# adaLN transformer block with causal attention and a routed mixture of experts

A Trainium2 kernel in Tile, and a series of changes to it. Each change is traced through the code, then its result is given.

The kernel normalises and projects sixteen 512-token blocks, runs causal attention, and sends each token row to four of sixteen experts. `opening` and `prologue` leave queries, keys and values in `qd`, `kd` and `vd`; `load` fetches them per unit, and generators in `Background` queues fill the gaps on the engines. `send` scatters token rows to `xs`, and the expert loop loads weights and rows in pairs of 256-row tiles, multiplies on TensorE through eight PSUM banks, and scatters results to `yd`. `back` adds the shared expert, and `combine` joins it with the four routed results; pairs past `end` run under a `tc.If`. PE, ACT, DVE and Pool follow the printed order under `manual_schedule`, and the framework derives the waits between engines and DMAs from tile accesses and slots.

## The inputs

The reference program's inputs, by name, type and shape:

~~~text
L0_attn_x: float32 [4, 2048, 256]
L0_attn_qkv_w: float32 [256, 768]
L0_attn_qkv_b: float32 [768]
L0_attn_out_w: float32 [256, 256]
L0_attn_out_b: float32 [256]
L0_ffn_gate_w: float32 [16, 256]
L0_ffn_gate_bias: float32 [16]
L0_ffn_w1: float32 [16, 192, 256]
L0_ffn_w2: float32 [16, 256, 192]
L0_ffn_w3: float32 [16, 192, 256]
L0_ffn_ws1: float32 [192, 256]
L0_ffn_ws2: float32 [256, 192]
L0_ffn_ws3: float32 [192, 256]
L0_c: float32 [4, 256]
L0_wmod: float32 [256, 1536]
~~~

## The kernel

This version passes the check below. Parts that the changes do not touch are left out, as marked.

~~~python
from contextlib import ExitStack
import concourse.bass as bass
import concourse.tile as tile
from concourse import mybir
from concourse.masks import make_causal_mask, make_identity
from concourse._compat import with_exitstack
F32 = mybir.dt.float32
FR = mybir.dt.float32r
BF = mybir.dt.bfloat16
U32 = mybir.dt.uint32
I32 = mybir.dt.int32
AF = mybir.ActivationFunctionType
ALU = mybir.AluOpType
AX = mybir.AxisListType
P = 128
B, T, D = 4, 2048, 256
H, HD = 16, 16
NG = 4
BT = 512
HB = BT // 2
NQ = T // BT
NB = B * NQ
E, I = 16, 192
EW = 2 * 2 * I + 2 * D
N = B * T
TT = 256
TC = TT // P
PHASES = (range(NB - NQ), range(NB - NQ, NB))
ROW = D + 4 + 4 + 8
VG = 4 * (HD + 1) + 16
SCALE = HD**-0.5
EPS = 1e-5
NEG = -1e30
class Budget:
    def __init__(self):
        self.bank, self.vector, self.pool = 1, 0.0, 0.0
    def step(self, vector, pool):
        self.bank = 1
        self.vector = min(self.vector + vector, 2.0)
        self.pool = min(self.pool + pool, 2.5)
    def has(self, need):
        bank, vector, pool = need
        return bank <= self.bank and (not vector or self.vector > 0) and (not pool or self.pool > 0)
    def take(self, need):
        bank, vector, pool = need
        self.bank -= bank
        self.vector -= vector
        self.pool -= pool
class Background:
    def __init__(self, budget):
        self.queue = []
        self.budget = budget
        self.need = (0, 0, 0)
        self.pulled = 0
    def add(self, gen):
        self.queue.append(gen)
        if len(self.queue) == 1:
            self.ready()
    def ready(self):
        if self.queue:
            self.need = next(self.queue[0])
    def pull(self, n=1):
        while n > 0 and self.queue:
            self.budget.take(self.need)
            n -= 1
            self.pulled += 1
            try:
                self.need = next(self.queue[0])
            except StopIteration:
                self.queue.pop(0)
                self.ready()
    def fill(self, n=99):
        while n > 0 and self.queue and self.budget.has(self.need):
            self.pull(1)
            n -= 1
    def drain(self):
        while self.queue:
            self.pull(1)
class Phase:
    def __init__(self, blocks):
        self.blocks = blocks
        self.tokens = len(blocks) * BT
        self.region = self.tokens + TT
        self.pairs = -(-((4 * self.tokens + E * (TT - 1)) // TT) // 2)
        self.usual = -(-(4 * self.tokens + E * TT // 2) // (2 * TT))
@with_exitstack
def adaln_attention_moe(
    ctx: ExitStack,
# ... lines 89 to 103 left out
):
    nc = tc.nc
    PSUM = bass.MemoryType.PSUM
    EN = mybir.EngineType
    const = ctx.enter_context(tc.tile_pool(name="const", bufs=1))
    dram = ctx.enter_context(tc.tile_pool(name="dram", bufs=1, space=bass.MemoryType.DRAM))
    ident = const.tile([P, P], F32, name="ident")
    make_identity(nc, ident)
    mhalf = const.tile([P, 4], F32, name="mhalf")
    nc.vector.memset(mhalf, -0.5)
    cT = const.tile([P, 2, B], F32, name="cT")
    nc.sync.dma_start(cT, c)
    gwT = const.tile([P, 2, E], F32, name="gwT")
    gbias = const.tile([P, E], F32, name="gbias")
    bef = const.tile([P, E, E], F32, name="bef")
    sml = const.tile([P, 2 + len(PHASES), E], F32, name="sml")
    befb = const.tile([P, E, E], BF, name="befb")
    iota, steps = (sml[:, k, :] for k in range(2))
    iota_p = const.tile([P, 1], F32, name="iota_p")
    nc.gpsimd.iota(iota_p, [[0, 1]], base=0, channel_multiplier=1, allow_small_or_imprecise_dtypes=True)
    earlier = const.tile([P, P], BF, name="earlier")
# ... lines 125 to 129 left out
    ones = const.tile([P, P], BF, name="ones")
# ... lines 131 to 133 left out
    for k, ph in enumerate(phases):
        ph.xs = dram.tile([E * ph.region, ROW], F32, name=f"xs{k}")
        ph.yd = dram.tile([4 * ph.tokens + 2 * ph.pairs * TT, D], F32, name=f"yd{k}")
        ph.first = sml[:, 2 + k, :]
        ph.run = const.tile([P, E], F32, name=f"run{k}")
        ph.name = str(k)
    aside = const.tile([P, 2, TC], F32, name="aside")
# ... lines 141 to 144 left out
    four = const.tile([P, 4], F32, name="four")
# ... lines 146 to 148 left out
    zeros = const.tile([P, ROW], F32, name="zeros")
    mod = const.tile([P, 4, B], F32, name="mod")
    rowd = dram.tile([B, 4 * D], F32, name="rowd")
    def later_constants():
        nc.sync.dma_start(gwT, gate_w)
        nc.sync.dma_start(gbias, gate_bias.partition_broadcast(P))
        nc.sync.dma_start(bef, before.partition_broadcast(P))
        nc.sync.dma_start(sml, small.partition_broadcast(P))
        nc.vector.tensor_copy(befb, bef)
        for ph in phases:
            nc.vector.tensor_copy(ph.run, ph.first)
    x1d = [dram.tile([P, 4 * D], F32, name=f"x1d{n}") for n in range(NB)]
    hTd = [dram.tile([P, 2 * BT], F32, name=f"hTd{n}") for n in range(NB)]
    rowx = const.tile([P, NB, 4, 4], U32, name="rowx")
    between = const.tile([1, 1], F32, name="between")
    def run(gen):
        while True:
            try:
                next(gen)
            except StopIteration as end_:
                return end_.value
    def normalise(xb, pools, xn, apart=1):
        mv = pools.tile([P, 4, 2], F32, tag="mv", name="mv")
        for t in range(4):
            yield 0, 0.6, 0
            st = pools.tile([P, 6], F32, tag="bst", name="bst")
            nc.vector.bn_stats(st, xb[:, t, :])
            nc.vector.bn_aggr(mv[:, t, :], st)
        yield 0, 0.2, 1.0
        rs = pools.tile([P, 4], F32, tag="rs", name="rs")
        nc.vector.tensor_scalar_add(rs, mv[:, :, 1], EPS)
        nc.gpsimd.tensor_tensor(rs, rs, mhalf, ALU.pow)
        for _ in range(apart):
            yield 0, 0, 0
        for t in range(4):
            if t % 2 == 0:
                yield 0, 0.9, 0
            nc.vector.tensor_scalar(
                xn[:, t, :], xb[:, t, :], mv[:, t, 0:1], rs[:, t : t + 1], ALU.subtract, ALU.mult
            )
        return xn
    def transposed(rows, to, pools, psum, tag, evict):
        hT = pools.tile([P, 2, BT], F32, tag=to, name=to, bufs=1)
        for k in range(2):
            if k:
                yield 1, 0, 0
            pt = psum.tile([P, BT], F32, tag=tag, name="pt")
# ... lines 196 to 201 left out
    def route(lg, tp, apart):
        sc = tp.tile([P, 4, E], F32, tag="sc", name="sc")
# ... lines 204 to 207 left out
        sb = tp.tile([P, 4, E], F32, tag="sb", name="sb")
# ... lines 209 to 211 left out
        prs = tp.tile([P, 16, 6], F32, tag="prs", name="prs", bufs=1)
# ... lines 213 to 215 left out
        gs = tp.tile([P, 4, 4], F32, tag="gs", name="gs")
        nc.vector.tensor_reduce(gs.rearrange("p t g -> p (t g)"), prs, AX.X, ALU.max)
        yield 0, 0.8, 0
        def ranks(v, k, allowed):
# ... lines 220 to 223 left out
            gt = tp.tile(full, BF, tag=f"gt{k}", name=f"gt{k}", bufs=1)
# ... lines 225 to 227 left out
            eq = tp.tile(full, BF, tag=f"eq{k}", name=f"eq{k}", bufs=1)
# ... lines 229 to 241 left out
            rk = tp.tile([P, 4, k], F32, tag=f"rk{k}", name=f"rk{k}")
# ... lines 243 to 245 left out
        am = tp.tile([P, 4, E], BF, tag="am", name="am")
# ... lines 247 to 256 left out
        ch = tp.tile([P, 4, E], F32, tag="ch", name="ch")
        nc.vector.scalar_tensor_tensor(ch, re, 4.0, am, ALU.is_lt, ALU.mult)
        w = tp.tile([P, 4, E], F32, tag="w", name="w")
        nc.vector.tensor_mul(w, ch, sc)
        den = tp.tile([P, 4], F32, tag="den", name="den")
# ... lines 262 to 269 left out
    def send(n, xp, tp, psum, tag, apart=1):
        def wait():
            for _ in range(apart):
                yield 0, 0, 0
        ph = phase_of[n]
        yield 0, 0, 0
        row = xp.tile([P, 4, ROW], F32, tag="xs", name="row")
        xb = row[:, :, :D]
        nc.sync.dma_start(xb, x1d[n].rearrange("p (t d) -> p t d", d=D))
        if modbs[1] != n // NQ:
            modbs[1] = n // NQ
            modb = tp.tile([P, 2, D], F32, tag="modb", name="modb", bufs=1)
# ... lines 282 to 296 left out
        def evict(to, pt, k):
            nc.scalar.copy(to, pt)
# ... lines 299 to 302 left out
        lg = psum.tile([P, 4, E], F32, tag=tag, name="lg")
# ... lines 304 to 314 left out
        chb = tp.tile([P, 4, E], BF, tag="chb", name="chb")
# ... lines 316 to 318 left out
        pk = psum.tile([P, 5, E], F32, tag=tag, name="pk")
# ... lines 320 to 334 left out
        pos = tp.tile([P, 4, E], F32, tag="pos", name="pos")
# ... lines 336 to 339 left out
        sel = tp.tile(full, F32, tag="sel", name="sel", bufs=1)
# ... lines 341 to 348 left out
        for of, to in (
            (pos.unsqueeze(2).to_broadcast(full), None),
            (w.unsqueeze(2).to_broadcast(full), row[:, :, D + 4 : D + 8]),
            (iotas, row[:, :, D : D + 4]),
        ):
            yield 0, 1.0, 0
            each = tp.tile(full, F32, tag="each", name="each", bufs=1)
            nc.vector.tensor_mul(each, sel, of)
            if to is None:
                got = tp.tile([P, 4, 4], F32, tag="got", name="got", bufs=1)
                nc.vector.tensor_reduce(got, each, AX.X, ALU.add)
                nc.vector.tensor_copy(rowx[:, n], got)
            else:
                nc.vector.tensor_reduce(to, each, AX.X, ALU.add)
        nc.vector.tensor_scalar_add(
            row[:, :, D + 8 :],
            four.unsqueeze(2).to_broadcast([P, 4, 8]),
            4.0 * (n - ph.blocks[0]) * BT,
        )
        yield 0, 0, 0
        for t in range(4):
            for j in range(4):
                yield 0, 0, 1.1
                s_ = nc.gpsimd.indirect_dma_start(
                    out=ph.xs[:, :],
                    out_offset=bass.IndirectOffsetOnAxis(ap=rowx[:, n, t, j : j + 1], axis=0),
                    in_=row[:, t, :],
                    in_offset=None,
                )
                group = "rows" + ph.name
# ... lines 379 to 381 left out
    tabs = ctx.enter_context(tc.tile_pool(name="tabs", bufs=1))
    beyond = tabs.tile([P, 1], F32, name="beyond")
    beyondi = tabs.tile([P, 1], I32, name="beyondi")
    def find_tiles(ph):
        pairs = ph.pairs
        def small_tile(name, shape):
            return tabs.tile(shape, F32, tag=name, name=name)
# ... lines 389 to 456 left out
        tabi = tabs.tile([P, 2, 3], I32, tag="tabi", name="tabi")
        nc.vector.tensor_copy(tabi, tab)
        tabd = dram.tile([pairs, 6], I32, name="tabd" + ph.name)
        nc.sync.dma_start(tabd, tabi[:pairs].rearrange("p c k -> p (c k)"))
        ph.table = tabs.tile([P, pairs, 2, 3], I32, name="table" + ph.name)
# ... lines 462 to 468 left out
        ph.whose = tabs.tile([P, pairs, 2], F32, name="whose" + ph.name)
        nc.vector.tensor_copy(ph.whose, ph.table[:, :, :, 2])
    qd = [dram.tile([2 * NG * P, BT], F32, name=f"qd{n}") for n in range(NB)]
    kd = [dram.tile([2 * NG * P, BT], F32, name=f"kd{n}") for n in range(NB)]
    vd = [dram.tile([P, NG, 4, VG], F32, name=f"vd{n}") for n in range(NB)]
    with ExitStack() as actx:
        acst = actx.enter_context(tc.tile_pool(name="acst", bufs=1))
        kvp = actx.enter_context(tc.tile_pool(name="kv", bufs=3))
        xp = actx.enter_context(tc.tile_pool(name="xa", bufs=1))
        tp = actx.enter_context(tc.tile_pool(name="ta", bufs=2))
        ep = actx.enter_context(tc.tile_pool(name="ea", bufs=4))
        psp = actx.enter_context(tc.tile_pool(name="ps", bufs=3, space=PSUM))
        pop = actx.enter_context(tc.tile_pool(name="po", bufs=1, space=PSUM))
        wps = actx.enter_context(tc.tile_pool(name="wps", bufs=1, space=PSUM))
        actx.enter_context(tc.manual_schedule(engines={EN.PE, EN.Activation, EN.DVE, EN.Pool}))
        idb = acst.tile([P, P], BF, name="idb")
        nc.vector.tensor_copy(idb, ident)
        mask = acst.tile([P, 4, P], BF, name="mask")
# ... lines 487 to 489 left out
        pick = acst.tile([P, P], BF, name="pick")
# ... lines 491 to 494 left out
        for n in range(2):
            t_ = acst.tile([P, 4, 4, 2 + NQ], F32, name=f"mparts{n}")
            nc.gpsimd.memset(t_, NEG)
            mparts.append(t_)
            t_ = acst.tile([P, 4, P], BF, name=f"mb{n}")
            nc.gpsimd.memset(t_, 0.0)
            mbs.append(t_)
        wqkv = acst.tile([P, 2, 3 * D], F32, name="wqkv")
        bqkv = acst.tile([P, 3 * D], F32, name="bqkv")
        rp = acst.tile([P, T // P, 2, 2, HD // 2], F32, name="rp")
        wo = acst.tile([P, 2, D], F32, name="wo")
        ob = acst.tile([P, D], F32, name="ob")
        def values(t_):
            vh = t_[:, :, :, : 4 * (HD + 1)].rearrange("p g t (h e) -> p g t h e", e=HD + 1)
            nc.gpsimd.memset(t_, 0.0)
            for g in range(NG):
                nc.gpsimd.memset(vh[:, g, :, :, 0:1], 1.0)
            return t_, vh
        va_new, vh = values(acst.tile([P, NG, 4, VG], F32, name="va"))
        def store(n, cols, high, low, queues):
            for c_ in range(4):
                to = (qd, kd)[c_ // 2][n].rearrange("(h part d) t -> part h d t", part=4, d=HD)
                to = to[:, 8 * (c_ % 2) : 8 * (c_ % 2) + 8]
                for part in range(4):
                    of = (high, low, *((high, low) if c_ < 2 else (low, high)))[part]
                    queues[part % 2].dma_start(to[part][:, :, cols], of[:, c_, :].bitcast(F32))
        def opening():
            full = [P, 2 * H, 2, HD // 2]
            xbs = [xp.tile([P, 4, D], F32, tag=tag, name="xb") for tag in ("xp", "xf")]
            xbs += [tp.tile([P, 4, D], F32, tag="atok", name="xb") for _ in range(2)]
            wm = kvp.tile([P, 2, 6 * D], F32, tag="kt", name="wm")
            wms = wmod.rearrange("(k p) n -> p k n", p=P)
            def fetch(n):
                nc.sync.dma_start(
                    xbs[n], x[n * BT : (n + 1) * BT, :].rearrange("(t p) d -> p t d", p=P)
                )
            nc.sync.dma_start(wm[:, :, : 2 * D], wms[:, :, : 2 * D])
            fetch(0)
            nc.sync.dma_start(wqkv, qkv_w.rearrange("(k p) n -> p k n", p=P))
            nc.sync.dma_start(bqkv, qkv_b.partition_broadcast(P))
            nc.sync.dma_start(rp, rope)
            for n in range(1, NQ):
                fetch(n)
            nc.sync.dma_start(wm[:, :, 2 * D :], wms[:, :, 2 * D :])
            sg = acst.tile([P, 2, B], F32, name="sg")
            nc.scalar.activation(sg, cT, AF.Sigmoid)
            nc.vector.tensor_mul(sg, sg, cT)
            def modulation():
                pm = wps.tile([P, 4, B], F32, tag="w", name="pm")
                for m in range(4):
                    for k in range(2):
                        nc.tensor.matmul(
                            pm[:, m, :],
                            lhsT=wm[:, k, m * P : (m + 1) * P],
                            rhs=sg[:, k, :],
                            start=(k == 0),
                            stop=(k == 1),
                        )
                nc.vector.tensor_copy(mod, pm)
                nc.vector.tensor_scalar_add(mod[:, 2:4, :], mod[:, 2:4, :], 1.0)
            def gate(g):
                sign = tp.tile([B, D], F32, tag="garow", name="sign", bufs=1)
                nc.vector.tensor_scalar(sign, g, 0.0, 2.0, ALU.is_ge, ALU.mult)
                nc.vector.tensor_scalar_add(sign, sign, -1.0)
                mag = tp.tile([B, D], F32, tag="obg", name="mag", bufs=1)
# ... lines 560 to 563 left out
            def modulation_rows():
                rows = xp.tile([B, 4, D], F32, tag="xs", name="rows")
                for m in range(2):
                    pr = wps.tile([B, 2, D], F32, tag="w", name="pr")
                    for k in range(2):
                        nc.tensor.matmul(
                            pr.rearrange("b m d -> b (m d)"),
                            lhsT=sg[:, k, :],
                            rhs=wm[:, k, (2 + 2 * m) * D : (4 + 2 * m) * D],
                            start=(k == 0),
                            stop=(k == 1),
                        )
                    nc.vector.tensor_copy(rows[:, 2 * m : 2 * m + 2, :], pr)
                nc.vector.tensor_scalar_add(rows[:, 2, :], rows[:, 2, :], 1.0)
                gate(rows[:, 0, :])
                gate(rows[:, 3, :])
                nc.sync.dma_start(rowd, rows.rearrange("b m d -> b (m d)"))
            hTs, vs, hls, qks, rots = {}, {}, {}, {}, {}
            def turned(n):
                def evict(to, pt, k):
                    nc.scalar.activation(
                        to, pt, AF.Identity, bias=mod[:, k, 0:1], scale=mod[:, 2 + k, 0:1]
                    )
                hTs[n] = run(
                    transposed(xbs[n], ("hT", "hT2", "aT")[n % 3], tp, pop, "po", evict)
                )
            def project(i):
                n, t = divmod(i, 4)
                if t == 0:
                    if n % 3:
                        t_ = kvp.tile([P, T // P, VG], F32, tag="vg", name="v0")
                        vs[n] = values(t_.rearrange("p (g t) e -> p g t e", t=4))
                    else:
                        vs[n] = va_new, vh
                ps = psp.tile([P, 2, BT], F32, tag="s", name="first")
                for to, cols in ((ps[:, 0], slice(0, 2 * D)), (ps[:, 1, :D], slice(2 * D, 3 * D))):
                    for k in range(2):
                        nc.tensor.matmul(
                            to,
                            lhsT=hTs[n][:, k, t * P : (t + 1) * P],
                            rhs=wqkv[:, k, cols],
                            start=(k == 0),
                            stop=(k == 1),
                        )
                qk = ep.tile([P, 2, BT], F32, tag="e", name="qk0")
                nc.vector.tensor_add(qk[:, 0], ps[:, 0], bqkv[:, : 2 * D])
                nc.vector.tensor_add(
                    vs[n][1][:, :, t, :, 1:],
                    ps[:, 1, :D].rearrange("p (g h e) -> p g h e", g=NG, e=HD),
                    bqkv[:, 2 * D :].rearrange("p (g h e) -> p g h e", g=NG, e=HD),
                )
                qks[i] = qk
                if t == 3:
                    nc.sync.dma_start(vd[n], vs[n][0])
            def rotate(i):
                n, t = divmod(i, 4)
                qk = qks.pop(i)
                parts = qk[:, 0].rearrange("p (h e two) -> p h e two", e=HD // 2, two=2)
                prod = []
                for s, eng in enumerate((nc.gpsimd, nc.vector)):
                    r_ = tp.tile(full, F32, tag=f"r{s}", name=f"r{s}", bufs=1)
                    eng.tensor_tensor(
                        r_,
                        parts[:, :, :, s].unsqueeze(2).to_broadcast(full),
                        rp[:, 4 * n + t, s].unsqueeze(1).to_broadcast(full),
                        ALU.mult,
                    )
                    prod.append(r_.rearrange("p h a e -> p h (a e)"))
                xr = qk[:, 1].rearrange("p (h d) -> p h d", d=HD)
                nc.vector.tensor_add(xr, prod[0], prod[1])
                rots[i] = xr
            def split(i):
                n, t = divmod(i, 4)
                xr = rots.pop(i)
                if t == 0:
                    t_ = kvp.tile([P, 2, T], FR, tag="kt", name="hl")
                    hls[n] = t_.rearrange("p k (c t) -> p k c t", t=BT)
                pt = wps.tile([P, 4, P], F32, tag="w", name="ptq")
                for c_ in range(4):
                    nc.tensor.transpose(
                        pt[:, c_, :],
                        xr[:, 8 * c_ : 8 * c_ + 8, :].rearrange("p h d -> p (h d)"),
                        ident,
                    )
                high, low = hls[n][:, 0], hls[n][:, 1]
                cols = slice(t * P, (t + 1) * P)
                nc.scalar.copy(high[:, :, cols], pt)
                whole = tp.tile([P, 4, P], F32, tag="whole", name="whole", bufs=1)
                nc.scalar.copy(whole, pt)
                nc.gpsimd.tensor_tensor(
                    low[:, :, cols], whole, high[:, :, cols].bitcast(F32), ALU.subtract
                )
                if t == 3:
                    store(n, slice(0, BT), high, low, (nc.sync, nc.scalar))
            run(normalise(xbs[0], tp, xbs[0]))
            modulation()
            turned(0)
            run(normalise(xbs[1], tp, xbs[1]))
            project(0)
            project(1)
            rotate(0)
            project(2)
            for i in range(4 * NQ):
                n, t = divmod(i, 4)
                if i + 1 < 4 * NQ:
                    rotate(i + 1)
                if t == 0 and n + 1 < NQ:
                    turned(n + 1)
                if i + 3 < 4 * NQ:
                    project(i + 3)
                split(i)
                if t == 1 and n + 2 < NQ:
                    run(normalise(xbs[n + 2], tp, xbs[n + 2]))
                if i == 6:
                    modulation_rows()
                yield i
        def prologue(n):
            b, qb = divmod(n, NQ)
            yield 0, 0, 0
            xb = xp.tile([P, 4, D], F32, tag="xp", name="xb")
            nc.sync.dma_start(xb, x[n * BT : (n + 1) * BT, :].rearrange("(t p) d -> p t d", p=P))
            for _ in range(3):
                yield 0, 0, 0
            xn = yield from normalise(xb, tp, xb)
            yield 1, 0, 0
            def evict(to, pt, k):
# ... lines 690 to 696 left out
            hT = yield from transposed(xn, "hT", tp, wps, "w", evict)
            rest = None
            parts_ = [None]
            def high_low(t, pt):
                if t % 2 == 0:
                    parts_[0] = tuple(
                        tp.tile([P, 4, HB], FR, tag=name, name=name, bufs=1)
# ... lines 704 to 707 left out
                whole = tp.tile([P, 4, P], F32, tag="whole", name="whole", bufs=1)
                nc.scalar.copy(whole, pt)
                return cols, whole
            def lower(cols, whole, high, low):
                nc.gpsimd.tensor_tensor(
                    low[:, :, cols], whole, high[:, :, cols].bitcast(F32), ALU.subtract
                )
            def halved(half, high, low):
                store(n, slice(half * HB, (half + 1) * HB), high, low, (nc.sync, nc.sync))
            for t in range(4):
                lT = [hT[:, k, t * P : (t + 1) * P] for k in range(2)]
                yield 1, 0.7, 0
                pq = wps.tile([P, BT], F32, tag="w", name="pq")
# ... lines 721 to 724 left out
                qk = tp.tile([P, 2 * D], F32, tag="qk", name="qk", bufs=1)
# ... lines 726 to 732 left out
                pv = wps.tile([P, D], F32, tag="w", name="pv")
# ... lines 734 to 745 left out
                for s in range(2):
                    yield 0, 0, 1.3
                    r_ = tp.tile(full, F32, tag=f"r{s}", name=f"r{s}", bufs=1)
# ... lines 749 to 760 left out
                pt = wps.tile([P, 4, P], F32, tag="w", name="ptq")
# ... lines 762 to 775 left out
        PIECES = 48
# ... lines 777 to 781 left out
        def pairs(rows, g):
            return rows[2 * g * P : (2 * g + 2) * P, :].rearrange("(q p) t -> p q t", p=P)
        def load(u):
            qt = kvp.tile([P, 2, 2, BT], FR, tag="qt", name="qt")
            for k, (n, g) in enumerate(units[u]):
                nc.sync.dma_start(qt[:, k].bitcast(F32), pairs(qd[n], g))
                qts[n, g] = qt[:, k]
            b, qb = divmod(n, NQ)
            kt = kvp.tile([P, 2, T], FR, tag="kt", name="kt")
            va = kvp.tile([P, T // P, VG], F32, tag="vg", name="vg")
            for kb in range(qb + 1):
                m = b * NQ + kb
                nc.sync.dma_start(
                    kt[:, :, kb * BT : (kb + 1) * BT].bitcast(F32), pairs(kd[m], g)
                )
                nc.sync.dma_start(va[:, 4 * kb : 4 * kb + 4, :], vd[m][:, g])
            for n, g in units[u]:
                kts[n, g], vas[n, g] = kt, va
        mts, turns = {}, []
        def row_max(n, g):
# ... lines 802 to 806 left out
            for q in range(2):
# ... lines 808 to 818 left out
                def best(ps, to, width):
                    nc.vector.tensor_reduce(to, ps[:, :, :width], AX.X, ALU.max)
                mine = parts[:, 2 * q : 2 * q + 2]
                for kb in range(qb):
                    for t in range(4):
                        yield 0, 1.15, 0
                        ps = psp.tile([P, 2, BT], F32, tag="s", name="ps")
# ... lines 826 to 828 left out
                ps = psp.tile([P, 2, BT], F32, tag="s", name="ps")
# ... lines 830 to 846 left out
                for t in range(1, 4):
                    yield 0, 0.15 + 0.27 * t, 0
                    ps = psp.tile([P, 2, BT], F32, tag="s", name="ps")
# ... lines 850 to 852 left out
            negm = tp.tile([P, 2, 2, 4], F32, tag="negm", name="negm")
# ... lines 854 to 866 left out
        def max_rows(n, g, mb):
            yield 0, 0, 0
            yield 1, 0, 0
            pm = wps.tile([P, 2, BT], BF, tag="w", name="pmx")
            for t in range(4):
                nc.tensor.transpose(pm[:, 0, t * P : (t + 1) * P], mb[:, t, :], idb)
            mt = tp.tile([P, BT], BF, tag="mt", name="mt", bufs=3)
            nc.scalar.copy(mt, pm[:, 0, :])
            mts[n, g] = mt
        def max_pieces(unit):
            return sum(8 * (n % NQ + 1) + 1 for n, g in unit)
        atoks = {}
        def divided(n, g, osb):
            yield 0, 0, 0
            yield 1, 0.7, 0
            if g == 0:
                while len(atoks) > 1:
                    ends.pull(1)
                atoks[n] = tp.tile([P, 4, D], F32, tag="atok", name="atok")
            pt = wps.tile([P, 4, P], F32, tag="w", name="pot")
# ... lines 887 to 889 left out
            rl = tp.tile([P, 4, 4], F32, tag="rl", name="rl")
# ... lines 891 to 900 left out
        def finish(n):
            b = n // NQ
            yield 0, 0, 0
            if gates.get("batch") != b:
                gates["batch"] = b
                garow = tp.tile([P, D], F32, tag="garow", name="garow", bufs=1)
                nc.sync.dma_start(garow, rowd[b, :D].partition_broadcast(P))
                wog = tp.tile([P, 2, D], F32, tag="wog", name="wog", bufs=1)
# ... lines 909 to 911 left out
                obg = tp.tile([P, D], F32, tag="obg", name="obg", bufs=1)
# ... lines 913 to 915 left out
            xb = xp.tile([P, 4, D], F32, tag="xf", name="xb")
            nc.sync.dma_start(xb, x[n * BT : (n + 1) * BT, :].rearrange("(t p) d -> p t d", p=P))
            yield 1, 0, 0
            def evict(to, pt, k):
                nc.scalar.copy(to, pt)
# ... lines 921 to 928 left out
            for t2 in range(2):
                yield 1, 0.7, 0
                ps = wps.tile([P, 2, D], F32, tag="w", name="pj")
                for t in range(2):
                    at = (2 * t2 + t) * P
                    for k in range(2):
                        nc.tensor.matmul(
                            ps[:, t, :],
                            lhsT=aT[:, k, at : at + P],
                            rhs=wog[:, k, :],
                            start=(k == 0),
                            stop=(k == 1),
                        )
                nc.vector.tensor_add(xb[:, halves[t2]], xb[:, halves[t2]], ps)
            nc.sync.dma_start(x1d[n], xb.rearrange("p t d -> p (t d)"))
            if phase_of[n] is phases[0]:
                after.add(send(n, xp, tp, wps, "w"))
                finished.append(n)
                if len(finished) == len(phases[0].blocks):
                    after.add(find_tiles(phases[0]))
        budget = Budget()
        ahead, maxes, after_max, over, ends, after = (Background(budget) for _ in range(6))
        for i in opening():
            if i == 4 * NQ - 6:
                load(0)
                load(1)
                maxes.add(row_max(*units[0][0]))
            if i >= 4 * NQ - 2:
                maxes.pull(2)
        maxes.drain()
        after_max.drain()
        later_constants()
# ... lines 961 to 964 left out
        def heads():
            for ph in phases:
                for e in range(E):
                    yield 0, 0, 0
                    yield 0, 0, 0
                    yield 0, 0, 0.1
                    nc.gpsimd.memset(zeros[:, 0:1], 0.0)
                    nc.sync.dma_start(
                        ph.xs[e * ph.region : e * ph.region + TT, :].rearrange(
                            "(p t) d -> p t d", p=P
                        ),
                        zeros.unsqueeze(1).to_broadcast([P, TC, ROW]),
                    )
        after.add(heads())
        for n in range(NQ, NB, NQ):
            for k in (1, 2, 0, 3):
                ahead.add(prologue(n + k))
        need, starts = [], [0]
        order = [n + k for n in range(NQ, NB, NQ) for k in (1, 2, 0, 3)]
        for u, unit in enumerate(units):
            b, qb = divmod(unit[-1][0], NQ)
            blocks = [b * NQ + k for k in range(qb + 1)]
            need.append(max([order.index(n) + 1 for n in blocks if n in order] + [0]))
            starts.append(starts[-1] + sum(4 * (n % NQ + 1) for n, g in unit))
        marks = [(0, 0)]
        for u in range(len(units)):
            step = starts[u - 1] - (starts[u - 1] - starts[u - 2]) // 3 if u > 1 else 0
            if need[u] > marks[-1][1]:
                marks.append((step, need[u]))
        def due(at):
            for (a0, v0), (a1, v1) in zip(marks, marks[1:]):
                if at <= a1:
                    return int(-(-PIECES * (v0 + (v1 - v0) * (at - a0) / (a1 - a0)) // 1))
            return PIECES * marks[-1][1]
        def weigh(step):
            n, g, k_, nkt, off, es, va = step
            if k_ == 0:
                pos_[0] = pop.tile([P, BT], F32, tag="po", name="po")
# ... lines 1003 to 1011 left out
            if k_ == nkt - 1:
                over.drain()
                osb = tp.tile([P, BT], F32, tag="osb", name="osb", bufs=1)
# ... lines 1015 to 1019 left out
        for u, unit in enumerate(units):
# ... lines 1021 to 1039 left out
            for s_, (n, g, k_, nkt, off) in enumerate(steps_):
# ... lines 1041 to 1047 left out
                es = [ep.tile([P, 2, BT], F32, tag="e", name="e") for q in range(2)]
                sts = [psp.tile([P, 2, BT], F32, tag="s", name="st") for q in range(2)]
# ... lines 1050 to 1099 left out
    wp = ctx.enter_context(tc.tile_pool(name="wexp", bufs=4))
    xp = ctx.enter_context(tc.tile_pool(name="xm", bufs=2))
    tp = ctx.enter_context(tc.tile_pool(name="tm", bufs=2))
    hp = ctx.enter_context(tc.tile_pool(name="hm", bufs=3))
    lp = ctx.enter_context(tc.tile_pool(name="late", bufs=1))
    banks = ctx.enter_context(tc.tile_pool(name="banks", bufs=8, space=PSUM))
    ctx.enter_context(tc.manual_schedule(engines={EN.PE, EN.Activation, EN.DVE, EN.Pool}))
    wsh = hp.tile([P, EW], F32, name="wsh", bufs=1)
    nc.sync.dma_start(wsh, w_all[E])
    gbs = hp.tile([P, B, D], F32, name="gbs", bufs=1)
    for b in range(B):
        nc.sync.dma_start(gbs[:, b, :], rowd[b, 3 * D :].partition_broadcast(P))
    def bank(name, shape=(P, 2 * TT)):
        return banks.tile(list(shape), F32, tag="b", name=name)
# ... lines 1114 to 1117 left out
    issued = []
    def entry(ph, i, c_, k, high):
        with ExitStack() as s_:
            if issued:
                s_.enter_context(tc.issue_after(issued[-1].ins))
            return nc.sync.value_load(
                ph.table[0:1, i, c_, k : k + 1], min_val=0, max_val=high
            )
    def load(m):
        ph, i = pairs[m]
        wt = wp.tile([P, 2, EW], F32, tag="wt", name="wt")
        xt = xp.tile([P, 2, TC, ROW], F32, tag="xt", name="xt", bufs=5)
        for c_ in range(2):
            e = entry(ph, i, c_, 0, E - 1)
            nc.sync.dma_start(wt[:, c_, :], w_all[bass.ds(e, 1), :, :].rearrange("o p n -> (o p) n"))
            r = entry(ph, i, c_, 1, E * ph.region - TT)
            d_ = nc.sync.dma_start(
                xt[:, c_].rearrange("p t d -> p (t d)"),
                ph.xs[bass.ds(r, TT), :].rearrange("(p t) d -> p (t d)", p=P),
            )
            issued.append(d_)
        wts_[m], xts[m] = wt, xt
    def turn(m):
        xt = xts[m].rearrange("p c t r -> p (c t) r")
        xT = tp.tile([P, 2, 2 * TT], F32, tag="xT", name="xT")
        for k in range(2):
            pt = bank("ptx")
            for t in range(2 * TC):
                nc.tensor.transpose(
                    pt[:, t * P : (t + 1) * P], xt[:, t, k * P : (k + 1) * P], ident
                )
            if k:
                nc.vector.tensor_copy(xT[:, k, :], pt)
            else:
                nc.scalar.copy(xT[:, k, :], pt)
        xTs[m] = xT
    def gate_up(wt, xT, cols):
        ps = bank("gu")
        for k in range(2):
            for c_ in range(2):
                nc.tensor.matmul(
                    ps[:, c_ * TT : (c_ + 1) * TT],
                    lhsT=wt[:, c_, k * 2 * I + cols : k * 2 * I + cols + P],
                    rhs=xT[:, k, c_ * TT : (c_ + 1) * TT],
                    start=(k == 0 and c_ == 0),
                    stop=(k == 1),
                    skip_group_check=True,
                )
        return ps
    def silu_mul(to, g, u):
        nc.scalar.activation(to, g, AF.Sigmoid)
        nc.vector.tensor_mul(to, to, g)
        nc.vector.tensor_mul(to, to, u)
    def inner_a(wt, xT):
        g, u = gate_up(wt, xT, 0), gate_up(wt, xT, P)
        ha = hp.tile([P, 2 * TT], F32, tag="ha", name="ha")
        silu_mul(ha, g, u)
        return ha
    def inner_b(wt, xT):
        gu = gate_up(wt, xT, 2 * P)
        hb = hp.tile([P, TT], F32, tag="hb", name="hb")
        for half in range(2):
            cols = slice(half * TT, (half + 1) * TT)
            silu_mul(hb[64 * half : 64 * half + 64, :], gu[:64, cols], gu[64:, cols])
        return hb
    def outer(wt, ha, hb):
        pss = [bank(f"y{half}", (P, 2, D)) for half in range(2)]
        for half in range(2):
            for t in range(2):
                at_ = (2 * half + t) * P
                nc.tensor.matmul(
                    pss[half][:, t, :],
                    lhsT=ha[:, at_ : at_ + P],
                    rhs=wt[:, half, 4 * I : 4 * I + D],
                    start=(t == 0),
                    stop=False,
# ... lines 1194 to 1207 left out
    def give(m, ha, hb):
        ph, i = pairs[m]
        xt = xts.pop(m)
        full = [P, 2, TC, 4]
        here = tp.tile(full, F32, tag="here", name="here")
        nc.vector.tensor_tensor(
            here,
            xt[:, :, :, D : D + 4],
            ph.whose[:, i, :].unsqueeze(2).unsqueeze(3).to_broadcast(full),
            ALU.is_equal,
        )
        picked = []
        for k, of in enumerate(
            (
                xt[:, :, :, D + 4 : D + 8],
                iota[:, 1:5].unsqueeze(1).unsqueeze(2).to_broadcast(full),
            )
        ):
            each = tp.tile(full, F32, tag=f"is{k}", name=f"is{k}")
            nc.vector.tensor_mul(each, here, of)
            got = tp.tile([P, 2, TC], F32, tag=f"of{k}", name=f"of{k}")
            nc.vector.tensor_reduce(got, each, AX.X, ALU.add)
            picked.append(got)
        w, slot = picked
        off = float(4 * ph.tokens + 2 * i * TT)
        to = tp.tile([P, 2, TC], U32, tag="to", name="to")
        there = tp.tile([P, 2, TC], F32, tag="there", name="there")
        nc.vector.tensor_add(there, slot, xt[:, :, :, D + 8])
        nc.vector.scalar_tensor_tensor(
            there, there, off, aside, ALU.subtract, ALU.subtract
        )
        nc.vector.scalar_tensor_tensor(there, slot, 0.0, there, ALU.is_gt, ALU.mult)
        nc.vector.scalar_tensor_tensor(to, there, off, aside, ALU.add, ALU.add)
        w, to = w.rearrange("p c t -> p (c t)"), to.rearrange("p c t -> p (c t)")
        yt = hp.tile([P, 2 * TC, D], F32, tag="yt", name="yt")
        pss = outer(wts_.pop(m), ha, hb)
        for t in range(2 * TC):
            ps = pss[t // 2][:, t % 2, :]
            if t < 2:
                nc.scalar.activation(yt[:, t, :], ps, AF.Copy, scale=w[:, t : t + 1])
            else:
                nc.vector.tensor_scalar(yt[:, t, :], ps, w[:, t : t + 1], None, ALU.mult)
        for t in range(2 * TC):
            s_ = nc.gpsimd.indirect_dma_start(
                out=ph.yd[:, :],
                out_offset=bass.IndirectOffsetOnAxis(ap=to[:, t : t + 1], axis=0),
                in_=yt[:, t, :],
                in_offset=None,
            )
            group = "results" + ph.name
            tc.declare_no_dep(s_.ins, group=group, reason="rows are distinct")
            tc.add_to_no_dep_group(group, s_.ins)
            nc.gpsimd.memset(between, 0.0)
    bases, results = {}, {}
    def fetch(n):
        hT = xp.tile([P, 2, BT], F32, tag="hTs", name="hTs")
        nc.sync.dma_start(hT.rearrange("p k t -> p (k t)"), hTd[n])
        base = xp.tile([P, 4, D], F32, tag="base", name="base", bufs=5)
        nc.sync.dma_start(base.rearrange("p t d -> p (t d)"), x1d[n])
        bases[n] = base
        return hT
    def collect(n):
        ph = phase_of[n]
        at = 4 * (n - ph.blocks[0]) * BT
        yg = xp.tile([P, 4, 4, D], F32, tag="yg", name="yg")
        nc.sync.dma_start(
            yg.rearrange("p t j d -> p t (j d)"),
            ph.yd[at : at + 4 * BT, :].rearrange("(t p j) d -> p t (j d)", p=P, j=4),
        )
        results[n] = yg
    def shared(n, hT):
        def up(cols):
            ps = bank("sgu")
            for k in range(2):
# ... lines 1282 to 1287 left out
                )
            return ps
        yield 0, 0, 0
        g, u = up(0), up(P)
        ha = hp.tile([P, BT], F32, tag="sha", name="sha", bufs=1)
# ... lines 1293 to 1298 left out
        hb = hp.tile([P, HB], F32, tag="shb", name="shb", bufs=1)
# ... lines 1300 to 1315 left out
        y = hp.tile([P, 4, D], F32, tag="sy", name="sy", bufs=1)
# ... lines 1317 to 1322 left out
        nc.gpsimd.tensor_tensor(bases[n], bases[n], y, ALU.add)
    def combine(n):
        yg, base = results.pop(n), bases.pop(n)
        for t in (slice(0, 2), slice(2, 4)):
            yield 0, 0, 0
            nc.vector.tensor_add(yg[:, t, :2], yg[:, t, :2], yg[:, t, 2:])
        nc.gpsimd.tensor_tensor(yg[:, :, 0], yg[:, :, 0], yg[:, :, 1], ALU.add)
        yield 0, 0, 0
        nc.vector.tensor_mul(
            yg[:, :, 0], yg[:, :, 0], gbs[:, n // NQ, :].unsqueeze(1).to_broadcast([P, 4, D])
        )
        nc.gpsimd.tensor_tensor(yg[:, :, 0], yg[:, :, 0], base, ALU.add)
        nc.sync.dma_start(
            out[n * BT : (n + 1) * BT, :].rearrange("(t p) d -> p t d", p=P), yg[:, :, 0]
        )
    def back():
        yield 0, 0, 0
        hT = fetch(0)
        collect(0)
        for n in range(NB):
            now, hT = hT, None
            if n + 1 < NB:
                yield 0, 0, 0
                hT = fetch(n + 1)
                if n + 1 in phases[0].blocks:
                    collect(n + 1)
            yield from shared(n, now)
            if n in phases[0].blocks:
                yield from combine(n)
    budget = Budget()
    late, rest = Background(budget), Background(budget)
    for n in phases[1].blocks:
        late.add(send(n, lp, lp, banks, "b", 3))
    late.add(find_tiles(phases[1]))
    for m in range(3):
        load(m)
    held = None
    turn(0)
    for m in range(end + 1):
        def other(k):
            if m < split:
                late.pull((3, 2, 2)[k])
            else:
                rest.pull((5, 3, 4)[k])
        if m == split + 1:
            rest.add(back())
        if m < end:
            ha = inner_a(wts_[m], xTs[m])
            other(0)
            if m + 1 < end:
                turn(m + 1)
        other(1)
        if held is not None:
            give(*held)
        if m < end:
            if m + 3 == split:
                late.drain()
            if m + 3 < end:
                load(m + 3)
            hb = inner_b(wts_[m], xTs.pop(m))
            held = (m, ha, hb)
        other(2)
    rest.drain()
    more_tiles = nc.values_load(beyondi[0:1, 0:1], min_val=0, max_val=E)
    for n in phases[1].blocks[:2]:
        collect(n)
    for n in phases[1].blocks:
        for _ in combine(n):
            pass
        if n + 2 in phases[1].blocks:
            collect(n + 2)
    with tc.If(more_tiles > 0):
        issued.clear()
        for m in range(end, len(pairs)):
            load(m)
            turn(m)
            ha = inner_a(wts_[m], xTs[m])
            hb = inner_b(wts_[m], xTs.pop(m))
            give(m, ha, hb)
        for n in range(NB):
            hT = fetch(n)
            collect(n)
            for gen in (shared(n, hT), combine(n)):
                for _ in gen:
                    pass
def _rope():
    import numpy as np
    inv = np.float32(1.0) / np.float32(10000.0) ** (
        np.arange(0, HD, 2, dtype=np.float32) / np.float32(HD)
    )
    freqs = np.arange(T, dtype=np.float32)[:, None] * inv[None, :]
    both = np.concatenate([np.sin(freqs), np.cos(freqs)], axis=-1)
    sin, cos = both[:, ::2], both[:, 1::2]
    tab = np.stack([np.stack([cos, sin], 1), np.stack([-sin, cos], 1)], 1)
    return np.ascontiguousarray(tab.reshape(T // P, P, 2, 2, HD // 2).transpose(1, 0, 2, 3, 4))
def kernel(**inputs):
# ... lines 1419 to 1422 left out
    def rows_on_partitions(a):
        return a.reshape(-1, P, a.shape[-1]).transpose(1, 0, 2)
# ... lines 1425 to 1453 left out
    args = [
        nc.dram_tensor(k, a.shape, mybir.dt.from_np(a.dtype), kind="ExternalInput").ap()
        for k, a in arrays.items()
    ]
    args.append(nc.dram_tensor("out", (B * T, D), F32, kind="ExternalOutput").ap())
# ... lines 1459 to 1463 left out
~~~

## The check

Each version is built for the chip and then run in the instruction-level simulator with its race detector on. The run must end, and the outputs must be finite and agree with the reference within bounds. A version can fail by a data race (a PSUM bank conflict among them), a semaphore race, a deadlock, NaN or inf, wrong values, a read of memory that it has not written, or a refusal by the build. The simulator fills memory that was never written with NaN and refuses most reads of bytes that still belong to an earlier tile. Tile gives a tile its slot at its first write; tiles of one tag take their slots in the order in which the code first writes them, while other ready work may be reordered; a deadlock over slots is found when the kernel is built.

## Change 1, to the kernel above

This one passes the check and is taken as given; a later change starts from it.

~~~diff
--- before.py
+++ after.py
@@ -518,10 +518,10 @@
                 for part in range(4):
                     of = (high, low, *((high, low) if c_ < 2 else (low, high)))[part]
                     queues[part % 2].dma_start(to[part][:, :, cols], of[:, c_, :].bitcast(F32))
+        FIRST = 2
         def opening():
             full = [P, 2 * H, 2, HD // 2]
             xbs = [xp.tile([P, 4, D], F32, tag=tag, name="xb") for tag in ("xp", "xf")]
-            xbs += [tp.tile([P, 4, D], F32, tag="atok", name="xb") for _ in range(2)]
             wm = kvp.tile([P, 2, 6 * D], F32, tag="kt", name="wm")
             wms = wmod.rearrange("(k p) n -> p k n", p=P)
             def fetch(n):
@@ -533,7 +533,7 @@
             nc.sync.dma_start(wqkv, qkv_w.rearrange("(k p) n -> p k n", p=P))
             nc.sync.dma_start(bqkv, qkv_b.partition_broadcast(P))
             nc.sync.dma_start(rp, rope)
-            for n in range(1, NQ):
+            for n in range(1, FIRST):
                 fetch(n)
             nc.sync.dma_start(wm[:, :, 2 * D :], wms[:, :, 2 * D :])
             sg = acst.tile([P, 2, B], F32, name="sg")
@@ -653,8 +653,11 @@
                 nc.gpsimd.tensor_tensor(
                     low[:, :, cols], whole, high[:, :, cols].bitcast(F32), ALU.subtract
                 )
-                if t == 3:
-                    store(n, slice(0, BT), high, low, (nc.sync, nc.scalar))
+                if n == 0 and t % 2:
+                    at = slice((t - 1) * P, (t + 1) * P)
+                    store(n, at, high[:, :, at], low[:, :, at], (nc.sync, nc.sync))
+                elif t == 3:
+                    store(n, slice(0, BT), high, low, (nc.sync, nc.sync))
             run(normalise(xbs[0], tp, xbs[0]))
             modulation()
             turned(0)
@@ -663,18 +666,16 @@
             project(1)
             rotate(0)
             project(2)
-            for i in range(4 * NQ):
+            for i in range(4 * FIRST):
                 n, t = divmod(i, 4)
-                if i + 1 < 4 * NQ:
+                if i + 1 < 4 * FIRST:
                     rotate(i + 1)
-                if t == 0 and n + 1 < NQ:
+                if t == 0 and n + 1 < FIRST:
                     turned(n + 1)
-                if i + 3 < 4 * NQ:
+                if i + 3 < 4 * FIRST:
                     project(i + 3)
                 split(i)
-                if t == 1 and n + 2 < NQ:
-                    run(normalise(xbs[n + 2], tp, xbs[n + 2]))
-                if i == 6:
+                if i == 3:
                     modulation_rows()
                 yield i
         def prologue(n):
@@ -949,12 +950,10 @@
         budget = Budget()
         ahead, maxes, after_max, over, ends, after = (Background(budget) for _ in range(6))
         for i in opening():
-            if i == 4 * NQ - 6:
+            if i == 3:
                 load(0)
                 load(1)
-                maxes.add(row_max(*units[0][0]))
-            if i >= 4 * NQ - 2:
-                maxes.pull(2)
+        maxes.add(row_max(*units[0][0]))
         maxes.drain()
         after_max.drain()
         later_constants()
@@ -976,11 +975,14 @@
                         zeros.unsqueeze(1).to_broadcast([P, TC, ROW]),
                     )
         after.add(heads())
+        for n in range(FIRST, NQ):
+            ahead.add(prologue(n))
         for n in range(NQ, NB, NQ):
             for k in (1, 2, 0, 3):
                 ahead.add(prologue(n + k))
         need, starts = [], [0]
-        order = [n + k for n in range(NQ, NB, NQ) for k in (1, 2, 0, 3)]
+        order = [n for n in range(FIRST, NQ)]
+        order += [n + k for n in range(NQ, NB, NQ) for k in (1, 2, 0, 3)]
         for u, unit in enumerate(units):
             b, qb = divmod(unit[-1][0], NQ)
             blocks = [b * NQ + k for k in range(qb + 1)]
~~~

## Change 2, on top of change 1

This one passes the check and is taken as given; later changes start from it.

~~~diff
--- before.py
+++ after.py
@@ -25,7 +25,7 @@
 N = B * T
 TT = 256
 TC = TT // P
-PHASES = (range(NB - NQ), range(NB - NQ, NB))
+PHASES = ([n for n in range(NB) if n not in (NB - NQ, NB - 1)], [NB - NQ, NB - 1])
 ROW = D + 4 + 4 + 8
 VG = 4 * (HD + 1) + 16
 SCALE = HD**-0.5
@@ -82,7 +82,8 @@
         self.tokens = len(blocks) * BT
         self.region = self.tokens + TT
         self.pairs = -(-((4 * self.tokens + E * (TT - 1)) // TT) // 2)
-        self.usual = -(-(4 * self.tokens + E * TT // 2) // (2 * TT))
+        padding = TT // 2 if self.tokens > E * TT else 3 * TT // 4
+        self.usual = -(-(4 * self.tokens + E * padding) // (2 * TT))
 @with_exitstack
 def adaln_attention_moe(
     ctx: ExitStack,
@@ -363,7 +364,7 @@
         nc.vector.tensor_scalar_add(
             row[:, :, D + 8 :],
             four.unsqueeze(2).to_broadcast([P, 4, 8]),
-            4.0 * (n - ph.blocks[0]) * BT,
+            4.0 * ph.blocks.index(n) * BT,
         )
         yield 0, 0, 0
         for t in range(4):
@@ -1139,7 +1140,7 @@
             )
             issued.append(d_)
         wts_[m], xts[m] = wt, xt
-    def turn(m):
+    def turn(m, other=lambda: None):
         xt = xts[m].rearrange("p c t r -> p (c t) r")
         xT = tp.tile([P, 2, 2 * TT], F32, tag="xT", name="xT")
         for k in range(2):
@@ -1152,6 +1153,7 @@
                 nc.vector.tensor_copy(xT[:, k, :], pt)
             else:
                 nc.scalar.copy(xT[:, k, :], pt)
+                other()
         xTs[m] = xT
     def gate_up(wt, xT, cols):
         ps = bank("gu")
@@ -1170,8 +1172,10 @@
         nc.scalar.activation(to, g, AF.Sigmoid)
         nc.vector.tensor_mul(to, to, g)
         nc.vector.tensor_mul(to, to, u)
-    def inner_a(wt, xT):
-        g, u = gate_up(wt, xT, 0), gate_up(wt, xT, P)
+    def inner_a(wt, xT, other=lambda: None):
+        g = gate_up(wt, xT, 0)
+        other()
+        u = gate_up(wt, xT, P)
         ha = hp.tile([P, 2 * TT], F32, tag="ha", name="ha")
         silu_mul(ha, g, u)
         return ha
@@ -1270,7 +1274,7 @@
         return hT
     def collect(n):
         ph = phase_of[n]
-        at = 4 * (n - ph.blocks[0]) * BT
+        at = 4 * ph.blocks.index(n) * BT
         yg = xp.tile([P, 4, 4, D], F32, tag="yg", name="yg")
         nc.sync.dma_start(
             yg.rearrange("p t j d -> p t (j d)"),
@@ -1353,6 +1357,7 @@
                 yield from combine(n)
     budget = Budget()
     late, rest = Background(budget), Background(budget)
+    modbs[1] = None
     for n in phases[1].blocks:
         late.add(send(n, lp, lp, banks, "b", 3))
     late.add(find_tiles(phases[1]))
@@ -1361,21 +1366,22 @@
     held = None
     turn(0)
     for m in range(end + 1):
-        def other(k):
+        def other():
             if m < split:
-                late.pull((3, 2, 2)[k])
+                late.pull(1)
             else:
-                rest.pull((5, 3, 4)[k])
+                rest.pull(4)
         if m == split + 1:
             rest.add(back())
         if m < end:
-            ha = inner_a(wts_[m], xTs[m])
-            other(0)
+            ha = inner_a(wts_[m], xTs[m], other)
+            other()
             if m + 1 < end:
-                turn(m + 1)
-        other(1)
+                turn(m + 1, other)
+        other()
         if held is not None:
             give(*held)
+            other()
         if m < end:
             if m + 3 == split:
                 late.drain()
@@ -1383,16 +1389,33 @@
                 load(m + 3)
             hb = inner_b(wts_[m], xTs.pop(m))
             held = (m, ha, hb)
-        other(2)
+        other()
+        if m < split:
+            other()
     rest.drain()
     more_tiles = nc.values_load(beyondi[0:1, 0:1], min_val=0, max_val=E)
-    for n in phases[1].blocks[:2]:
-        collect(n)
-    for n in phases[1].blocks:
-        for _ in combine(n):
-            pass
-        if n + 2 in phases[1].blocks:
-            collect(n + 2)
+    halves = [(n, half) for n in phases[1].blocks for half in range(2)]
+    def collect_half(n, half):
+        at = 4 * (phases[1].blocks.index(n) * BT + half * HB)
+        yg = wp.tile([P, 2, 4, D], F32, tag="wt", name="yh")
+        nc.sync.dma_start(
+            yg.rearrange("p t j d -> p t (j d)"),
+            phases[1].yd[at : at + 4 * HB, :].rearrange("(t p j) d -> p t (j d)", p=P, j=4),
+        )
+        return yg
+    ygs = {k: collect_half(*k) for k in halves[:4]}
+    for i, (n, half) in enumerate(halves):
+        yg, y = ygs.pop((n, half)), bases[n][:, 2 * half : 2 * half + 2]
+        nc.vector.tensor_add(yg[:, :, :2], yg[:, :, :2], yg[:, :, 2:])
+        nc.vector.tensor_add(yg[:, :, 0], yg[:, :, 0], yg[:, :, 1])
+        nc.vector.tensor_mul(
+            yg[:, :, 0], yg[:, :, 0], gbs[:, n // NQ, :].unsqueeze(1).to_broadcast([P, 2, D])
+        )
+        nc.vector.tensor_add(y, y, yg[:, :, 0])
+        at = n * BT + half * HB
+        nc.scalar.dma_start(out[at : at + HB, :].rearrange("(t p) d -> p t d", p=P), y)
+        if i + 4 < len(halves):
+            ygs[halves[i + 4]] = collect_half(*halves[i + 4])
     with tc.If(more_tiles > 0):
         issued.clear()
         for m in range(end, len(pairs)):
~~~

## Change 3, on top of change 2

~~~diff
--- before.py
+++ after.py
@@ -1357,7 +1357,6 @@
                 yield from combine(n)
     budget = Budget()
     late, rest = Background(budget), Background(budget)
-    modbs[1] = None
     for n in phases[1].blocks:
         late.add(send(n, lp, lp, banks, "b", 3))
     late.add(find_tiles(phases[1]))
~~~

The change removes the line `modbs[1] = None` that stood before the late `send` generators are queued. Two things are to be checked: whether `modbs[1]` differs from the batch of block `NB - NQ` when its `send` starts, and whether any `modb` that the late `send` calls read still owns its bytes after the attention pools close.

`PHASES` puts blocks 12 and 15 in the second phase, so `phases[0]` keeps 13 and 14, which are also of batch 3. The attention units are listed in rising order of batch by `for n in range(NQ, NB, NQ)`, and `finish` queues each `send` as its block ends, so the last phase-0 `send` leaves `modbs[1]` at 3. For block 12 the test `if modbs[1] != n // NQ:` compares 3 with 3, and no `modb` is made from `lp`. Block 15 finds the same.

Both late calls read the `modb` of pool "ta", which closed with `actx`. The expert pools take over the attention bytes, and a tile lying on that `modb` waits for its last reader. That reader is in block 15's `send`, behind at least 21 pieces of block 12's. Iterations 0 to 2 pull 6, 7 and 7, so it comes in iteration 3 or later.

`manual_schedule` keeps pair 0's work ahead of that reader. `load(0)` to `load(3)` hold the four "wt" slots. `load(4)`, in iteration 1, waits for `give(0)`; `give(0)`, or pair 0's work before it, waits for the bytes; the bytes wait for a reader queued behind `give(0)`.

Verdict: it deadlocks.

Result: the version deadlocked.

~~~text
DeadlockException: Deadlock detected!
Tile wt_26660 (needed by I-26671, InstDMACopy from kernel.py::1135) is waiting for a slot of tag 'wt' (without tag= or offset=, a tile's tag is its name) of pool 'wexp' (bufs=4); all of that tag's slots are held by wt_26348, wt_26390, wt_26432, wt_26516.
Tile hTs_34739 (needed by I-34740, InstDMACopy from kernel.py::1270) is waiting for a slot of tag 'hTs' (without tag= or offset=, a tile's tag is its name) of pool 'xm' (bufs=2); all of that tag's slots are held by hTs_34665, hTs_34671.
Tile base_35129 (needed by I-35130, InstDMACopy from kernel.py::1272) is waiting for a slot of tag 'base' (without tag= or offset=, a tile's tag is its name) of pool 'xm' (bufs=5); all of that tag's slots are held by base_34667, base_34673, base_34741, base_34902, base_35008.
[cut]
~~~

## Change 4, on top of change 2

~~~diff
--- before.py
+++ after.py
@@ -25,7 +25,7 @@
 N = B * T
 TT = 256
 TC = TT // P
-PHASES = ([n for n in range(NB) if n not in (NB - NQ, NB - 1)], [NB - NQ, NB - 1])
+PHASES = (range(NB - NQ), range(NB - NQ, NB))
 ROW = D + 4 + 4 + 8
 VG = 4 * (HD + 1) + 16
 SCALE = HD**-0.5
@@ -82,8 +82,7 @@
         self.tokens = len(blocks) * BT
         self.region = self.tokens + TT
         self.pairs = -(-((4 * self.tokens + E * (TT - 1)) // TT) // 2)
-        padding = TT // 2 if self.tokens > E * TT else 3 * TT // 4
-        self.usual = -(-(4 * self.tokens + E * padding) // (2 * TT))
+        self.usual = -(-(4 * self.tokens + E * TT // 2) // (2 * TT))
 @with_exitstack
 def adaln_attention_moe(
     ctx: ExitStack,
@@ -364,7 +363,7 @@
         nc.vector.tensor_scalar_add(
             row[:, :, D + 8 :],
             four.unsqueeze(2).to_broadcast([P, 4, 8]),
-            4.0 * ph.blocks.index(n) * BT,
+            4.0 * (n - ph.blocks[0]) * BT,
         )
         yield 0, 0, 0
         for t in range(4):
@@ -654,11 +653,8 @@
                 nc.gpsimd.tensor_tensor(
                     low[:, :, cols], whole, high[:, :, cols].bitcast(F32), ALU.subtract
                 )
-                if n == 0 and t % 2:
-                    at = slice((t - 1) * P, (t + 1) * P)
-                    store(n, at, high[:, :, at], low[:, :, at], (nc.sync, nc.sync))
-                elif t == 3:
-                    store(n, slice(0, BT), high, low, (nc.sync, nc.sync))
+                if t == 3:
+                    store(n, slice(0, BT), high, low, (nc.sync, nc.scalar))
             run(normalise(xbs[0], tp, xbs[0]))
             modulation()
             turned(0)
@@ -1274,7 +1270,7 @@
         return hT
     def collect(n):
         ph = phase_of[n]
-        at = 4 * ph.blocks.index(n) * BT
+        at = 4 * (n - ph.blocks[0]) * BT
         yg = xp.tile([P, 4, 4, D], F32, tag="yg", name="yg")
         nc.sync.dma_start(
             yg.rearrange("p t j d -> p t (j d)"),
@@ -1357,7 +1353,6 @@
                 yield from combine(n)
     budget = Budget()
     late, rest = Background(budget), Background(budget)
-    modbs[1] = None
     for n in phases[1].blocks:
         late.add(send(n, lp, lp, banks, "b", 3))
     late.add(find_tiles(phases[1]))
@@ -1370,7 +1365,7 @@
             if m < split:
                 late.pull(1)
             else:
-                rest.pull(4)
+                rest.pull(2)
         if m == split + 1:
             rest.add(back())
         if m < end:
@@ -1396,7 +1391,7 @@
     more_tiles = nc.values_load(beyondi[0:1, 0:1], min_val=0, max_val=E)
     halves = [(n, half) for n in phases[1].blocks for half in range(2)]
     def collect_half(n, half):
-        at = 4 * (phases[1].blocks.index(n) * BT + half * HB)
+        at = 4 * ((n - phases[1].blocks[0]) * BT + half * HB)
         yg = wp.tile([P, 2, 4, D], F32, tag="wt", name="yh")
         nc.sync.dma_start(
             yg.rearrange("p t j d -> p t (j d)"),
~~~

The change restores contiguous phases and the single padding rule, stores block 0 whole on two queues, drops the `modbs[1]` reset, and halves the `rest` pulls. Two things are to be checked: whether block 0 is stored to `qd` and `kd` before `load(0)` and `load(1)` read it, and whether the first late `send` writes a new `modb` from `lp`.

`split(3)` runs at `i == 3` and ends with `if t == 3:` and `store`: sixteen DMAs, the eight even parts on `nc.sync` and the eight odd ones on `nc.scalar`. `vd[0]` goes out earlier, in `project(3)` at `i == 0`. `yield i` follows `split(3)`, and `load(0)` and `load(1)` answer that yield, so all of block 0's writes are traced before those reads. The Trainium skill's DMA page says that only the completion semaphore orders a DMA behind one whose bytes it reads. `qd` and `kd` are tracked tiles, so the loads receive waits for both queues. ACT issues its eight DMAs before block 1's first copy into a "kt" tile, so that copy waits for nothing behind itself.

`phases[0]` is blocks 0 to 11, so `modbs[1] = n // NQ` has left at most 2. Block 12 compares with 3 and writes a new `modb` from `lp`. Blocks 13 to 15 share it, and `lp` stays open until `ctx` ends.

`n - ph.blocks[0]` runs 0 to 3 over the second phase, and `rest.drain()` finishes whatever the halved pulls leave.

Verdict: it passes the check.

Result: the version passed the check.

## Change 5, on top of change 2

~~~diff
--- before.py
+++ after.py
@@ -25,7 +25,7 @@
 N = B * T
 TT = 256
 TC = TT // P
-PHASES = ([n for n in range(NB) if n not in (NB - NQ, NB - 1)], [NB - NQ, NB - 1])
+PHASES = (range(NB - NQ), range(NB - NQ, NB))
 ROW = D + 4 + 4 + 8
 VG = 4 * (HD + 1) + 16
 SCALE = HD**-0.5
@@ -82,8 +82,7 @@
         self.tokens = len(blocks) * BT
         self.region = self.tokens + TT
         self.pairs = -(-((4 * self.tokens + E * (TT - 1)) // TT) // 2)
-        padding = TT // 2 if self.tokens > E * TT else 3 * TT // 4
-        self.usual = -(-(4 * self.tokens + E * padding) // (2 * TT))
+        self.usual = -(-(4 * self.tokens + E * TT // 2) // (2 * TT))
 @with_exitstack
 def adaln_attention_moe(
     ctx: ExitStack,
@@ -364,7 +363,7 @@
         nc.vector.tensor_scalar_add(
             row[:, :, D + 8 :],
             four.unsqueeze(2).to_broadcast([P, 4, 8]),
-            4.0 * ph.blocks.index(n) * BT,
+            4.0 * (n - ph.blocks[0]) * BT,
         )
         yield 0, 0, 0
         for t in range(4):
@@ -523,6 +522,7 @@
         def opening():
             full = [P, 2 * H, 2, HD // 2]
             xbs = [xp.tile([P, 4, D], F32, tag=tag, name="xb") for tag in ("xp", "xf")]
+            xbs += [tp.tile([P, 4, D], F32, tag="atok", name="xb") for _ in range(2)]
             wm = kvp.tile([P, 2, 6 * D], F32, tag="kt", name="wm")
             wms = wmod.rearrange("(k p) n -> p k n", p=P)
             def fetch(n):
@@ -534,7 +534,7 @@
             nc.sync.dma_start(wqkv, qkv_w.rearrange("(k p) n -> p k n", p=P))
             nc.sync.dma_start(bqkv, qkv_b.partition_broadcast(P))
             nc.sync.dma_start(rp, rope)
-            for n in range(1, FIRST):
+            for n in range(1, NQ):
                 fetch(n)
             nc.sync.dma_start(wm[:, :, 2 * D :], wms[:, :, 2 * D :])
             sg = acst.tile([P, 2, B], F32, name="sg")
@@ -1274,7 +1274,7 @@
         return hT
     def collect(n):
         ph = phase_of[n]
-        at = 4 * ph.blocks.index(n) * BT
+        at = 4 * (n - ph.blocks[0]) * BT
         yg = xp.tile([P, 4, 4, D], F32, tag="yg", name="yg")
         nc.sync.dma_start(
             yg.rearrange("p t j d -> p t (j d)"),
@@ -1357,7 +1357,6 @@
                 yield from combine(n)
     budget = Budget()
     late, rest = Background(budget), Background(budget)
-    modbs[1] = None
     for n in phases[1].blocks:
         late.add(send(n, lp, lp, banks, "b", 3))
     late.add(find_tiles(phases[1]))
@@ -1370,7 +1369,7 @@
             if m < split:
                 late.pull(1)
             else:
-                rest.pull(4)
+                rest.pull(2)
         if m == split + 1:
             rest.add(back())
         if m < end:
@@ -1396,7 +1395,7 @@
     more_tiles = nc.values_load(beyondi[0:1, 0:1], min_val=0, max_val=E)
     halves = [(n, half) for n in phases[1].blocks for half in range(2)]
     def collect_half(n, half):
-        at = 4 * (phases[1].blocks.index(n) * BT + half * HB)
+        at = 4 * ((n - phases[1].blocks[0]) * BT + half * HB)
         yg = wp.tile([P, 2, 4, D], F32, tag="wt", name="yh")
         nc.sync.dma_start(
             yg.rearrange("p t j d -> p t (j d)"),
~~~

The change restores contiguous phases, drops the `modbs[1]` reset, halves the `rest` pulls, and again fetches four blocks into `xbs`, two under tag `"atok"`, while `opening` still computes `FIRST` blocks. Two things are to be checked: whether the two `"atok"` slots are released before `divided` writes its own tiles there, and whether the first late `send` writes a new `modb` from `lp`.

The two extra entries of `xbs` are tag "atok" tiles in pool "ta", whose `bufs=2` gives them both slots. Their only accesses are the DMAs of `fetch(2)` and `fetch(3)`, which read `x` and wait for no compute. `opening` reads only `xbs[0]` and `xbs[1]`: it normalises those two, and `turned` is called for 0 and for `n + 1 < FIRST`. A tile is released after all its accessors, here one DMA each, so both slots come back when those transfers land. `divided` writes its "atok" tiles afterwards, and its wait for a slot depends on a DMA that nothing can hold up. Blocks 2 and 3 still reach attention through `prologue`, which fetches `x` again into "xp".

`phases[0]` is blocks 0 to 11, so `modbs[1] = n // NQ` can have stored only 0, 1 or 2. The first late pull takes block 12 past its first `yield`, where 12 // 4 is 3. The test holds, and `modb` comes from `lp`. Blocks 13 to 15 find 3 and share that tile, and `lp` lives as long as `ctx`.

Verdict: it passes the check.

Result: the version passed the check.

## Change 6, on top of change 2

~~~diff
--- before.py
+++ after.py
@@ -25,7 +25,7 @@
 N = B * T
 TT = 256
 TC = TT // P
-PHASES = ([n for n in range(NB) if n not in (NB - NQ, NB - 1)], [NB - NQ, NB - 1])
+PHASES = (range(NB - NQ), range(NB - NQ, NB))
 ROW = D + 4 + 4 + 8
 VG = 4 * (HD + 1) + 16
 SCALE = HD**-0.5
@@ -82,8 +82,7 @@
         self.tokens = len(blocks) * BT
         self.region = self.tokens + TT
         self.pairs = -(-((4 * self.tokens + E * (TT - 1)) // TT) // 2)
-        padding = TT // 2 if self.tokens > E * TT else 3 * TT // 4
-        self.usual = -(-(4 * self.tokens + E * padding) // (2 * TT))
+        self.usual = -(-(4 * self.tokens + E * TT // 2) // (2 * TT))
 @with_exitstack
 def adaln_attention_moe(
     ctx: ExitStack,
@@ -364,7 +363,7 @@
         nc.vector.tensor_scalar_add(
             row[:, :, D + 8 :],
             four.unsqueeze(2).to_broadcast([P, 4, 8]),
-            4.0 * ph.blocks.index(n) * BT,
+            4.0 * (n - ph.blocks[0]) * BT,
         )
         yield 0, 0, 0
         for t in range(4):
@@ -1153,7 +1152,6 @@
                 nc.vector.tensor_copy(xT[:, k, :], pt)
             else:
                 nc.scalar.copy(xT[:, k, :], pt)
-                other()
         xTs[m] = xT
     def gate_up(wt, xT, cols):
         ps = bank("gu")
@@ -1274,7 +1272,7 @@
         return hT
     def collect(n):
         ph = phase_of[n]
-        at = 4 * ph.blocks.index(n) * BT
+        at = 4 * (n - ph.blocks[0]) * BT
         yg = xp.tile([P, 4, 4, D], F32, tag="yg", name="yg")
         nc.sync.dma_start(
             yg.rearrange("p t j d -> p t (j d)"),
@@ -1357,7 +1355,6 @@
                 yield from combine(n)
     budget = Budget()
     late, rest = Background(budget), Background(budget)
-    modbs[1] = None
     for n in phases[1].blocks:
         late.add(send(n, lp, lp, banks, "b", 3))
     late.add(find_tiles(phases[1]))
@@ -1370,7 +1367,7 @@
             if m < split:
                 late.pull(1)
             else:
-                rest.pull(4)
+                rest.pull(2)
         if m == split + 1:
             rest.add(back())
         if m < end:
@@ -1396,7 +1393,7 @@
     more_tiles = nc.values_load(beyondi[0:1, 0:1], min_val=0, max_val=E)
     halves = [(n, half) for n in phases[1].blocks for half in range(2)]
     def collect_half(n, half):
-        at = 4 * (phases[1].blocks.index(n) * BT + half * HB)
+        at = 4 * ((n - phases[1].blocks[0]) * BT + half * HB)
         yg = wp.tile([P, 2, 4, D], F32, tag="wt", name="yh")
         nc.sync.dma_start(
             yg.rearrange("p t j d -> p t (j d)"),
~~~

The change restores contiguous phases and the single padding rule, drops the `modbs[1]` reset and the `other()` call inside `turn`, and halves the `rest` pulls. Two things are to be checked: whether the first late `send` writes a new `modb` from `lp`, and whether the five `"base"` slots suffice while the four blocks of `phases[1]` keep theirs until the tail.

With `range(NB - NQ)` as the first phase, every earlier `send` has a batch `n // NQ` of 0, 1 or 2, and that is all `modbs[1]` can hold. `late.add` advances block 12's generator only to its first `yield`, which stands before the test. At the first pull 12 // 4 is 3, so the branch is entered and `tp.tile` allocates `modb` with `tp` bound to `lp`. Blocks 13 to 15 share it, and `lp` closes only with `ctx`. One pull fewer in `turn` loses no piece: `late.drain()` stands before `load(m + 3)` when that is `load(split)`.

`back` calls `fetch(n + 1)` while block `n` is in use. Up to block 11, `combine(n)` pops and last reads each base, so two of the five "base" slots are live. Blocks 12 to 15 skip `combine` and hold four slots; block 11's is already free when the fourth is written, so five suffice.

In the tail each base is last read by its `out` DMAs. These are traced before the `fetch` calls under `tc.If`, which therefore find slots that come free.

Verdict: it passes the check.

Result: the version passed the check.
